# The handshake between the engines that cut the hidden activations and the down projection, for the last expert of the second feed-forward pass

A Trainium2 kernel in raw Bass, reviewed for correctness before it was run.

## The reference

~~~python
import numpy as np
import jax
import jax.numpy as jnp
def _softmax(x, axis=-1):
    return jax.nn.softmax(x, axis=axis)
def _gelu(x):
    return jax.nn.gelu(x, approximate=True)
def _silu(x):
    return jax.nn.silu(x)
def _sigmoid(x):
    return jax.nn.sigmoid(x)
def _layernorm(x, axis=-1, eps=1e-05):
    m = jnp.mean(x, axis=axis, keepdims=True)
    v = jnp.var(x, axis=axis, keepdims=True)
    return (x - m) / jnp.sqrt(v + eps)
def _scatter_add(tgt, idx, src, axis=0):
    return tgt.at[idx].add(src)
def _segment_sum(src, seg, n):
    return jax.ops.segment_sum(src, seg, n)
kernel_name = 'mk_hybrid_d1_jaxref_r8_02353d'
def setup_inputs(seed: int=0):
    np.random.seed(seed)
    _w = jnp.asarray
    def _L0_attn_a_setup():
        import jax, jax.numpy as jnp
        import numpy as np
        B, L, D_MODEL, D_STATE = (8, 512, 128, 64)
        key = jax.random.key(seed)
        k1, k2, k3, k4 = jax.random.split(key, 4)
        u = jax.random.normal(k1, (B, L, D_MODEL), dtype=jnp.float32)
        A_log = jnp.log(jnp.arange(1, D_STATE + 1, dtype=jnp.float32))
        D = jax.random.normal(k2, (D_MODEL,), dtype=jnp.float32)
        C_re = jax.random.normal(k3, (D_MODEL, D_STATE), dtype=jnp.float32)
        C_im = jax.random.normal(k4, (D_MODEL, D_STATE), dtype=jnp.float32)
        log_dt = jnp.log(jnp.full((D_MODEL,), 0.01, dtype=jnp.float32))
        return {'u': u, 'A_log': A_log, 'D': D, 'C_re': C_re, 'C_im': C_im, 'log_dt': log_dt}
    _L0_attn_a_in = _L0_attn_a_setup()
    def _L0_attn_b_setup():
        import math
        import jax, jax.numpy as jnp
        import numpy as np
        N_EMBD = 128
        N_HEAD = 16
        N_QUERY_SETS = 4
        B, T = (8, 128)
        key = jax.random.key(seed)
        kx, kw1, kw2 = jax.random.split(key, 3)
        C = N_EMBD
        x = jax.random.normal(kx, (B, T, C), dtype=jnp.float32)
        W_attn = jax.random.normal(kw1, ((N_QUERY_SETS + 2) * C, C), dtype=jnp.float32) * (1.0 / math.sqrt(C))
        W_proj = jax.random.normal(kw2, (C, N_QUERY_SETS * C), dtype=jnp.float32) * (1.0 / math.sqrt(N_QUERY_SETS * C))
        return {'x': x, 'W_attn': W_attn, 'W_proj': W_proj}
    _L0_attn_b_in = _L0_attn_b_setup()
    def _L0_ffn_setup():
        import jax, jax.numpy as jnp
        import numpy as np
        D_MODEL = 128
        NUM_EXPERTS = 8
        TOP_K = 2
        B, S = (4, 256)
        key = jax.random.key(seed)
        ks = jax.random.split(key, 7)
        scale_in = 1.0 / np.sqrt(D_MODEL)
        scale_hid = 1.0 / np.sqrt(2 * D_MODEL)
        return {'x': jax.random.normal(ks[0], (B, S, D_MODEL), dtype=jnp.float32), 'Wg': jax.random.normal(ks[1], (D_MODEL, NUM_EXPERTS), dtype=jnp.float32) * scale_in, 'bg': jnp.zeros((NUM_EXPERTS,), dtype=jnp.float32), 'W1': jax.random.normal(ks[2], (NUM_EXPERTS, D_MODEL, 2 * D_MODEL), dtype=jnp.float32) * scale_in, 'b1': jnp.zeros((NUM_EXPERTS, 2 * D_MODEL), dtype=jnp.float32), 'W2': jax.random.normal(ks[3], (NUM_EXPERTS, 2 * D_MODEL, D_MODEL), dtype=jnp.float32) * scale_hid, 'b2': jnp.zeros((NUM_EXPERTS, D_MODEL), dtype=jnp.float32)}
    _L0_ffn_in = _L0_ffn_setup()
    _d = {'L0_attn_a_u': _L0_attn_a_in['u'], 'L0_attn_a_A_log': _L0_attn_a_in['A_log'], 'L0_attn_a_D': _L0_attn_a_in['D'], 'L0_attn_a_C_re': _L0_attn_a_in['C_re'], 'L0_attn_a_C_im': _L0_attn_a_in['C_im'], 'L0_attn_a_log_dt': _L0_attn_a_in['log_dt'], 'L0_attn_b_W_attn': _L0_attn_b_in['W_attn'], 'L0_attn_b_W_proj': _L0_attn_b_in['W_proj'], 'L0_ffn_Wg': _L0_ffn_in['Wg'], 'L0_ffn_bg': _L0_ffn_in['bg'], 'L0_ffn_W1': _L0_ffn_in['W1'], 'L0_ffn_b1': _L0_ffn_in['b1'], 'L0_ffn_W2': _L0_ffn_in['W2'], 'L0_ffn_b2': _L0_ffn_in['b2']}
    _x0 = _d['L0_attn_a_u']
    _d['L0_attn_a_u'] = jax.random.normal(jax.random.fold_in(jax.random.key(seed), 1), (16, 256, 128), dtype=_x0.dtype)
    del _x0
    return _d
def reference(L0_attn_a_u, L0_attn_a_A_log, L0_attn_a_D, L0_attn_a_C_re, L0_attn_a_C_im, L0_attn_a_log_dt, L0_attn_b_W_attn, L0_attn_b_W_proj, L0_ffn_Wg, L0_ffn_bg, L0_ffn_W1, L0_ffn_b1, L0_ffn_W2, L0_ffn_b2):
    def _L0_attn_a_ref(u, A_log, D, C_re, C_im, log_dt):
        import jax, jax.numpy as jnp
        import numpy as np
        B, L, D_MODEL, D_STATE = (8, 512, 128, 64)
        L_ = u.shape[1]
        dt = jnp.exp(log_dt)
        A = -jnp.exp(A_log)
        t = jnp.arange(L_, dtype=u.dtype)
        at = dt[:, None, None] * A[None, None, :] * t[None, :, None]
        K = jnp.einsum('mn,mln->ml', C_re, jnp.exp(at))
        u_f = jnp.fft.rfft(u.transpose(0, 2, 1), n=2 * L_)
        k_f = jnp.fft.rfft(K, n=2 * L_)
        y = jnp.fft.irfft(u_f * k_f, n=2 * L_)[..., :L_]
        return y.transpose(0, 2, 1) + u * D
    def _L0_attn_b_ref(x, W_attn, W_proj):
        import math
        import jax, jax.numpy as jnp
        import numpy as np
        N_EMBD = 128
        N_HEAD = 16
        N_QUERY_SETS = 4
        B, T = (8, 128)
        Bz, Tz, C = x.shape
        hd = C // N_HEAD
        scale = 1.0 / math.sqrt(hd)
        qkv = x @ W_attn.T
        parts = jnp.split(qkv, N_QUERY_SETS + 2, axis=-1)
        k = parts[-2].reshape(Bz, Tz, N_HEAD, hd).transpose(0, 2, 1, 3)
        v = parts[-1].reshape(Bz, Tz, N_HEAD, hd).transpose(0, 2, 1, 3)
        causal = jnp.tril(jnp.ones((Tz, Tz), dtype=bool))
        outs = []
        for g in range(N_QUERY_SETS):
            q = parts[g].reshape(Bz, Tz, N_HEAD, hd).transpose(0, 2, 1, 3)
            att = jnp.einsum('bhqd,bhkd->bhqk', q, k) * scale
            att = jnp.where(causal, att, -jnp.inf)
            att = jax.nn.softmax(att, axis=-1)
            y = jnp.einsum('bhqk,bhkd->bhqd', att, v)
            outs.append(y.transpose(0, 2, 1, 3).reshape(Bz, Tz, C))
        combined = jnp.concatenate(outs, axis=-1)
        return combined @ W_proj.T
    def _L0_ffn_ref(x, Wg, bg, W1, b1, W2, b2):
        import jax, jax.numpy as jnp
        import numpy as np
        D_MODEL = 128
        NUM_EXPERTS = 8
        TOP_K = 2
        B, S = (4, 256)
        Bb, Ss, D = x.shape
        E = Wg.shape[1]
        xf = x.reshape(-1, D)
        logits = xf @ Wg + bg
        probs = jax.nn.softmax(logits, axis=-1)
        w, idx = jax.lax.top_k(probs, TOP_K)
        w = w / jnp.sum(w, axis=-1, keepdims=True)
        comb = jnp.sum(jax.nn.one_hot(idx, E, dtype=xf.dtype) * w[..., None], axis=1)
        h = jax.nn.relu(jnp.einsum('nd,edh->enh', xf, W1) + b1[:, None, :])
        y = jnp.einsum('enh,ehd->end', h, W2) + b2[:, None, :]
        out = jnp.einsum('end,ne->nd', y, comb)
        return out.reshape(Bb, Ss, D)
    x = L0_attn_a_u
    x = x + _L0_attn_a_ref(_layernorm(x, axis=-1), L0_attn_a_A_log, L0_attn_a_D, L0_attn_a_C_re, L0_attn_a_C_im, L0_attn_a_log_dt)
    x = x + _L0_ffn_ref(_layernorm(x, axis=-1), L0_ffn_Wg, L0_ffn_bg, L0_ffn_W1, L0_ffn_b1, L0_ffn_W2, L0_ffn_b2)
    x = x + _L0_attn_b_ref(_layernorm(x, axis=-1), L0_attn_b_W_attn, L0_attn_b_W_proj)
    x = x + _L0_ffn_ref(_layernorm(x, axis=-1), L0_ffn_Wg, L0_ffn_bg, L0_ffn_W1, L0_ffn_b1, L0_ffn_W2, L0_ffn_b2)
    return x
_drawn_inputs = setup_inputs
def setup_inputs(seed=0):
    import zlib
    import numpy as np
    out = dict(_drawn_inputs(seed))
    spreads = {'L0_attn_a_log_dt': (-4.605170249938965, 0.2),
     'L0_ffn_bg': (0.0, 0.8),
     'L0_ffn_b1': (0.0, 0.8),
     'L0_ffn_b2': (0.0, 0.8)}
    factors = {}
    for name, (base, spread) in spreads.items():
        noise = np.random.default_rng([zlib.crc32(name.encode()), seed]).standard_normal(out[name].shape)
        drawn = base * np.exp(spread * noise) if base else spread * noise
        out[name] = jnp.asarray(drawn.astype(out[name].dtype))
    for name, factor in factors.items():
        out[name] = (out[name] * factor).astype(out[name].dtype)
    return out
~~~

## The kernel before

This version failed with a semaphore race:

~~~text
SemaphoreRace: DVE (I-8455) increments semaphore 181:low_second_half from 127 to 128 and is not ordered after PE (I-18325)'s wait for it >= 126, which can be met by Pool (I-2308) (incremented it to 126) and also by this update: on hardware the wait may pass after either.
~~~

Parts that the change does not touch are left out, as marked.

~~~python
import math
from contextlib import ExitStack
from dataclasses import dataclass
import numpy as np
import concourse.bass as bass
from concourse import mybir
F32 = mybir.dt.float32
F16 = mybir.dt.float16
U32 = mybir.dt.uint32
I32 = mybir.dt.int32
ALU = mybir.AluOpType
ACT = mybir.ActivationFunctionType
AX_X = mybir.AxisListType.X
P = 128
BATCH, SEQ, D = 16, 256, 128
HALVES = SEQ // P
TILES = BATCH * HALVES
STATES = 64
EXPERTS, HIDDEN = 8, 256
HBLK = HIDDEN // P
HEADS, SETS = 16, 4
HD = D // HEADS
EPS = 1e-5
FREQ = 2 * SEQ
BANK = 512
QUARTER = 64
QUARTERS = SEQ // QUARTER
GROUPS = D // 4
GRIDS = ((0, 8), (8, 16), (16, 32), (32, 48), (48, 64))
CONV_BATCHES = 4
CONV_CHUNKS = BATCH // CONV_BATCHES
CONV_TILES = CONV_BATCHES * HALVES
FFN_TILES = 4
FFN_CHUNKS = TILES // FFN_TILES
CH = FFN_TILES * P
QUADS, LANES = 4, 4
SLOT = 32
SCALE = 1.0 / math.sqrt(HD)
PAIRS = SETS // 2
TILE = 3 * BANK
BOTH = None
STEPS_Q = (((0, 0, 0), (1, 0, 0), (2, 1, BOTH)),
# ... lines 43 to 45 left out
SUMS_Q = ((0, 0, 1), (1, 0, 2), (1, 1, 2), (0, 1, 3))
STEPS_B = 4 * QUADS
PROBS = 7
KEYS, SWAPPED = SETS, SETS + 1
RDEN_MIN, RDEN_MAX = 1e-15, 1e25
MASKED = -1e38
WSCALE = 64.0
W_MIN, W_MAX, B1_MAX = 2.0 ** -3, 2.0 ** 7, 2.0 ** 13
B2_SCALE = 4.0
COMB = FFN_TILES * EXPERTS
COMB_ROWS = 3 * COMB
PRODUCTS = ((0, 0), (0, 1), (1, 0))
HRING = 4
LAG = 2
ROWS = 2 * LANES * HD
# ... lines 61 to 81 left out
def shape_constants():
    forward, taps, inverse = dft_constants()
    k = np.arange(P)[:, None]
    return {
# ... lines 86 to 91 left out
        "c_expert": np.tile(np.arange(EXPERTS, dtype=np.float32), (P, FFN_TILES, 1)),
# ... lines 93 to 96 left out
def build_in(nc, dr, out, ctx):
    def sb(name, shape, dt=F32, of=ctx):
        return of.enter_context(nc.sbuf_tensor(name, shape, dt))
    def sem(name):
        return ctx.enter_context(nc.semaphore(name))
    psum = ctx.enter_context(nc.psum_tensor("psum", [P, 8 * BANK], F32))
# ... lines 103 to 135 left out
    gap, wpair = sb("gap", [P, 2, FFN_TILES]), sb("wpair", [P, 2, 2, FFN_TILES])
    pick = sb("pick", [P, 2, 2, FFN_TILES, EXPERTS])
    comb, comb_y = sb("comb", [P, 2, FFN_TILES, EXPERTS]), sb("comb_y", [P, 2, FFN_TILES, EXPERTS])
    comb_t = sb("comb_t", [EXPERTS, 2, CH])
    comb_parts, comb_rows = sb("comb_parts", [P, 2, 3, COMB], F16), sb("comb_rows", [COMB_ROWS, 2, P], F16)
    with ExitStack() as own:
        tap_cols = sb("tap_in", [P, 2 * 2 * GROUPS + QUARTER + 1], of=own)
        skip_d = sb("skip_d", [1, D], of=own)
        mirror = sb("mirror", [P, BATCH, D], of=own)
        folded = sb("folded", [P, 2, 2, BANK], of=own)
        forward = sb("forward", [P, 4 * P], of=own)
        taps = sb("taps", [P, HALVES, 5 * P], of=own)
        inverse = sb("inverse", [P, 4, SEQ], of=own)
        w1_whole = sb("w1_whole", [P, EXPERTS, HIDDEN], of=own)
        w2_whole = sb("w2_whole", [P, EXPERTS * HBLK, D], of=own)
        b2_whole = sb("b2_whole", [COMB_ROWS, CH], of=own)
        neg_a, dt, z = sb("neg_a", [P, 1], of=own), sb("dt", [P, 2 * GROUPS], of=own), sb("z", [P, 2 * GROUPS], of=own)
        leap = sb("leap", [P, QUARTERS, 2 * GROUPS], of=own)
        powers = sb("powers", [P, 2 * GROUPS, QUARTER], of=own)
        weight = sb("weight", [P, GROUPS, 2, 2, 2, QUARTERS], of=own)
        tap_rows = sb("tap_rows", [P, GROUPS // LANES, 2 * QUARTER], of=own)
        ktap = sb("ktap", [P, HALVES, D], of=own)
        khat = sb("khat", [P, 5, D], of=own)
        prod = sb("prod", [P, 2, 4, BANK], of=own)
        yhat = sb("yhat", [P, 2, 4, BANK], of=own)
    with ExitStack() as own:
        at_x = sb("at_x", [P, 2, 2, SEQ], F16, of=own)
        parts = sb("parts", [P, 2, 2, SETS + 2, SEQ], F16, of=own)
        qstack = sb("qstack", [P, 2, QUADS, SETS, SEQ], F16, of=own)
        kstack = sb("kstack", [P, 2, QUADS, SEQ], F16, of=own)
        vstack = sb("vstack", [P, 2, HALVES, 2 * HD + HEADS * SLOT], of=own)
        with ExitStack() as inner:
            sb("prob_first_steps", [P, 2, TILE], of=inner)
            hidden_first = sb("hidden_first", [P, HRING, HBLK, CH], of=inner)
            hidden_parts_first = sb("hidden_parts_first", [P, HRING, 2, HBLK, CH], F16, of=inner)
        prob = sb("prob", [P, PROBS, TILE], of=own)
        o_tok = sb("o_tok", [P, 2, BANK], of=own)
        o_norm = sb("o_norm", [P, PAIRS, 2 * 2 * LANES, SLOT], of=own)
        rden = sb("rden", [P, 2, QUADS, 2 * 2 * LANES, 2], of=own)
        o_rows = sb("o_rows", [P, PAIRS, HALVES, 2, P], of=own)
    with ExitStack() as own:
        hidden_second = sb("hidden_second", [P, HRING, HBLK, CH], of=own)
        hidden_parts_second = sb("hidden_parts_second", [P, HRING, 2, HBLK, CH], F16, of=own)
    with ExitStack() as own:
        hidden_whole = sb("hidden_whole", [P, HRING, HBLK, CH], of=own)
        gen_w1 = sb("gen_w1", [P, EXPERTS, HIDDEN], of=own)
        gen_w2 = sb("gen_w2", [P, EXPERTS * HBLK, D], of=own)
    with ExitStack() as own:
        gen_xt = sb("gen_xt", [P, SEQ], of=own)
        gen_qk = sb("gen_qk", [P, SETS + 1, SEQ], of=own)
        gen_v = sb("gen_v", [P, HALVES, D], of=own)
        q_h, k_h = sb("gen_q_head", [HD, SETS, SEQ], of=own), sb("gen_k_head", [HD, SEQ], of=own)
        v_h = sb("gen_v_head", [P, HALVES, HD], of=own)
        gen_masked = sb("gen_masked", [P, HALVES, SEQ], of=own)
        raw = sb("gen_scores", [P, SETS, HALVES, SEQ], of=own)
        peak, shift = sb("gen_peak", [P, SETS * HALVES], of=own), sb("gen_shift", [P, SETS * HALVES], of=own)
        weights = sb("gen_weights", [P, SETS * HALVES, SEQ], of=own)
        total, inv_total = sb("gen_total", [P, SETS * HALVES], of=own), sb("gen_inverse", [P, SETS * HALVES], of=own)
        turned_w = sb("gen_turned", [P, SETS, 4 * P], of=own)
        o_h = sb("gen_out", [P, SETS * HALVES, HD], of=own)
        gen_tok, gen_rows = sb("gen_out_tokens", [P, SETS * D], of=own), sb("gen_out_rows", [P, SETS * P], of=own)
    BH = BATCH * HEADS
    kept_x = nc.dram_tensor("kept_x", [P, TILES, D], F32, kind="Internal").ap()
    scratch = nc.dram_tensor("qk_parts", [2, ROWS, QUADS, SETS + 2, SEQ], F16, kind="Internal").ap()
    dq = nc.dram_tensor("gen_q", [BH, SETS, HD, SEQ], F32, kind="Internal").ap()
    dk = nc.dram_tensor("gen_k", [BH, HD, SEQ], F32, kind="Internal").ap()
    dv = nc.dram_tensor("gen_v_rows", [BH, SEQ, HD], F32, kind="Internal").ap()
    do = nc.dram_tensor("gen_o", [BH, SETS, SEQ, HD], F32, kind="Internal").ap()
    x_tiles = dr["L0_attn_a_u"].rearrange("b (h p) m -> p (b h) m", p=P)
    out_tiles = out.rearrange("b (h p) m -> p (b h) m", p=P)
    w1_rows = dr["L0_ffn_W1"].rearrange("e d h -> d e h")
    w2_rows = dr["L0_ffn_W2"].rearrange("e (k p) d -> p (e k) d", p=P)
    s_cols, s_small, s_forward, s_taps, s_inverse, s_w1, s_w2, s_expw, s_attw = (sem(n) for n in (
        "landed_tap_cols", "landed_small", "landed_forward", "landed_taps", "landed_inverse", "landed_w1", "landed_w2",
        "landed_expert_rows", "landed_attn_weights"))
    s_x = [sem(f"landed_x{i}") for i in range(CONV_CHUNKS)]
    s_kept, s_stored = sem("kept_x_stored"), sem("out_stored")
    SMALL, EXPW, ATTW = 2 * 16, 6 * 16, 2 * 16
    @dataclass
    class Norm:
        stats: object
        agg: object
        eps: object
        rstd: object
        out: object
    def new_norm(tag):
        return Norm(*(sem(f"{tag}_{n}") for n in ("bn_stats", "bn_aggr", "var_eps", "rstd", "normed")))
    conv_norm, expert_norm, mixed_norm = new_norm("conv"), new_norm("expert"), new_norm("mixed")
    half_ready = sem("minus_half_set")
    dt_ready, z_ready, leaped, weight_zeroed, weight_ready, gridded, gridded_too, powered, tapped = (sem(n) for n in (
        "neg_a_dt", "z_ready", "leaped", "weight_zeroed", "weight_ready", "gridded", "gridded_by_gpsimd", "powered",
        "tapped"))
    ktap_copied, khat_up, khat_copied = sem("ktap_copied"), sem("khat_up"), sem("khat_copied")
    ktap_moved, skip_added = sem("ktap_moved"), sem("skip_added")
    rows_first, rows_second, taps_turned = sem("first_tap_rows"), sem("second_tap_rows"), sem("taps_turned")
    scaled, high_cut, low_cut, qkv_low = (sem(n) for n in ("weights_scaled", "high_cut", "low_cut", "qkv_low_cut"))
    LOWS = 2 * CONV_CHUNKS
    b2_high, b2_cut = sem("b2_high_cut"), sem("b2_cut")
    transformed, multiplied, combined, inverted, conv_out = (sem(n) for n in (
        "transformed", "multiplied", "combined", "inverted", "conv_out"))
    offset_ready, route_offset, conv_normed, fold_first, summed_up, differed = (sem(n) for n in (
        "offset_ready", "route_offset", "conv_normed_by_scalar", "first_folded", "fold_sums", "fold_differences"))
    xt_up, xt_copied, xt_high, xt_low, logit_up, routed, gap_exp = (sem(n) for n in (
        "xt_up", "xt_copied", "xt_high", "xt_low", "logits_up", "routed", "gap_exp"))
    combt_up, combt_copied, base_up, based = (sem(n) for n in ("comb_t_up", "comb_t_copied", "base_up", "based"))
    last_down, last_accum = sem("last_expert_down"), sem("last_expert_accumulated")
    hid_up, relued, low_first, low_second, down_up, accum = (sem(n) for n in (
        "hidden_up", "relued", "low_first_half", "low_second_half", "down_up", "accumulated"))
    STEPS = 13
    STACK = 2 * 2 * LANES * 16
    ranged, range_up, counted, count_up, judged = (sem(n) for n in (
        "weight_ranged", "weight_range_up", "counted", "count_up", "judged"))
    zeroed, at_up, at_high, at_low, qkv_up, hi_done, lo_done, v_up, v_copied = (sem(n) for n in (
        "v_zeroed", "at_x_up", "at_x_high", "at_x_low", "qkv_up", "qk_high", "qk_low", "v_up", "v_copied"))
    s_parts = [sem(f"parts_stored{i}") for i in range(2)]
    s_stack = [sem(f"stack_landed{i}") for i in range(2)]
    scored, exped, masked, weighed = (sem(n) for n in (
        "scored", "exped", "masked", "weighed"))
    turned, inverted_den, o_normed, rows_up, in_count, projected, attn_done = (sem(n) for n in (
        "out_turned", "den_inverted", "out_normed", "rows_turned", "range_counted", "projected", "attn_done"))
    g_stream, g_weights = sem("gen_stream_landed"), sem("gen_weights_landed")
    g_pe, g_act, g_dve, g_dma = (sem(n) for n in ("gen_tensor", "gen_scalar", "gen_vector", "gen_dma"))
    l_in, l_p, l_v, l_t, l_a, l_out = (sem(n) for n in (
        "loop_loads", "loop_tensor", "loop_vector", "loop_inverse", "loop_scalar", "loop_stores"))
    IN, PEN, VN, AN, OUTN = 16 * (2 + HALVES), 3, 5, 2, 16 * SETS
    @dataclass
    class Experts:
        at: int
        whole: bool
        x: object
        y: object
        hidden: object
        hidden_parts: object
        w1: object
        w2: object
    first = Experts(0, False, stream, mixed, hidden_first, hidden_parts_first, w1, w2)
    second = Experts(FFN_CHUNKS, False, stream, mixed, hidden_second, hidden_parts_second, w1, w2)
    gen_first = Experts(2 * FFN_CHUNKS, True, stream, mixed, hidden_whole, None, gen_w1, gen_w2)
    gen_second = Experts(3 * FFN_CHUNKS, True, stream, mixed, hidden_whole, None, gen_w1, gen_w2)
    def vector_norm_stats(e, norm, i, x, t0, n):
        for t in range(t0, t0 + n):
            last = e.bn_stats(stats[:, t, :], x[:, t, :])
        last.then_inc(norm.stats, 1)
        e.wait_ge(norm.stats, i + 1)
        for t in range(t0, t0 + n):
            last = e.bn_aggr(meanvar[:, t, :], stats[:, t, :])
        last.then_inc(norm.agg, 1)
        vector_norm_eps(e, norm, i, t0, n)
    def vector_norm_eps(e, norm, i, t0, n):
        e.wait_ge(norm.agg, i + 1)
        e.tensor_scalar(vareps[:, t0:t0 + n], meanvar[:, t0:t0 + n, 1], EPS, None, ALU.add).then_inc(norm.eps, 1)
    def gpsimd_norm_rstd(e, norm, i, t0, n):
        e.wait_ge(norm.eps, i + 1)
        e.tensor_tensor(rstd[:, t0:t0 + n], vareps[:, t0:t0 + n], minus_half[:, t0:t0 + n], ALU.pow)\
         .then_inc(norm.rstd, 1)
    def vector_norm_tiles(e, norm, i, x, t0, n):
        e.wait_ge(norm.rstd, i + 1)
        for t in range(t0, t0 + n):
            last = e.tensor_scalar(normed[:, t, :], x[:, t, :], meanvar[:, t, 0:1], rstd[:, t:t + 1],
                                   ALU.subtract, ALU.mult)
        return last
    def vector_norm_out(e, norm, i, x, t0, n):
        vector_norm_tiles(e, norm, i, x, t0, n).then_inc(norm.out, 1)
    def conv_source(t):
        return mirror[:, t // HALVES, :] if t % HALVES else stream[:, t, :]
    def vector_conv_stats(e, ch):
        tiles = range(ch * CONV_TILES, (ch + 1) * CONV_TILES)
        e.wait_ge(s_x[ch], 2 * 16)
        for t in tiles:
            last = e.bn_stats(stats[:, t, :], conv_source(t))
        last.then_inc(conv_norm.stats, 1)
        e.wait_ge(conv_norm.stats, ch + 1)
        for t in tiles:
            last = e.bn_aggr(meanvar[:, t, :], stats[:, t, :])
        last.then_inc(conv_norm.agg, 1)
        vector_norm_eps(e, conv_norm, ch, ch * CONV_TILES, CONV_TILES)
    def gpsimd_conv_rstd(e, ch):
        gpsimd_norm_rstd(e, conv_norm, ch, ch * CONV_TILES, CONV_TILES)
    def vector_conv_offset(e, ch):
        tiles = slice(ch * CONV_TILES, (ch + 1) * CONV_TILES)
        e.wait_ge(conv_norm.rstd, ch + 1)
        e.scalar_tensor_tensor(out=offset[:, tiles], in0=meanvar[:, tiles, 0], scalar=-1.0, in1=rstd[:, tiles],
                               op0=ALU.mult, op1=ALU.mult).then_inc(offset_ready, 1)
    def vector_conv_first(e):
        e.wait_ge(conv_norm.rstd, 1)
        for t in range(CONV_TILES):
            last = e.tensor_scalar(normed[:, t, :], conv_source(t), meanvar[:, t, 0:1], rstd[:, t:t + 1], ALU.subtract,
                                   ALU.mult)
        last.then_inc(conv_norm.out, 1)
        e.wait_ge(conv_norm.out, 1)
        for n, op in enumerate((ALU.add, ALU.subtract)):
            fold(e, 0, n, op).then_inc(fold_first, 1)
    def scalar_conv_normed(e, ch):
        e.wait_ge(offset_ready, ch)
        for t in range(ch * CONV_TILES, (ch + 1) * CONV_TILES):
            last = e.activation(normed[:, t, :], conv_source(t), ACT.Identity, scale=rstd[:, t:t + 1],
                                bias=offset[:, t:t + 1])
        last.then_inc(conv_normed, 1)
    def fold(e, ch, n, op):
        halves = normed[:, ch * CONV_TILES:(ch + 1) * CONV_TILES, :].rearrange("p (b h) m -> p h b m", h=HALVES)
        return e.tensor_tensor(folded[:, ch % 2, n, :].rearrange("p (b m) -> p b m", m=D), halves[:, 0], halves[:, 1], op)
    def wait_to_fold(e, ch):
        e.wait_ge(conv_normed, ch)
        if ch >= 2:
            e.wait_ge(transformed, 4 * (ch - 1))
    def gpsimd_fold(e, ch):
        wait_to_fold(e, ch)
        fold(e, ch, 0, ALU.add).then_inc(summed_up, 1)
    def vector_fold(e, ch):
        wait_to_fold(e, ch)
        fold(e, ch, 1, ALU.subtract).then_inc(differed, 1)
    def sync_loads(e):
        def load_x(i):
# ... lines 349 to 478 left out
    CUTS = [(flat, [cut[:, k].rearrange("p e h -> p (e h)") for k in range(2)])
# ... lines 480 to 495 left out
    def vector_cut_biases(e):
# ... lines 497 to 499 left out
        e.scalar_tensor_tensor(out=b2_parts[low, :], in0=b2_whole[low, :], scalar=B2_SCALE, in1=b2_parts[low, :],
                               op0=ALU.mult, op1=ALU.subtract).then_inc(b2_cut, 1)
    def gpsimd_low_weights(e, i, n):
        flat, (high, low) = CUTS[i]
        share = flat.shape[1] // CONV_CHUNKS
        cols = slice(n * share, (n + 1) * share)
        e.wait_ge(high_cut, i + 1)
        e.tensor_tensor(low[:, cols], flat[:, cols], high[:, cols], ALU.subtract)\
         .then_inc(low_cut if i < 2 else qkv_low, 1)
    FORWARD_ORDER = (0, 2, 1, 3)
# ... lines 510 to 532 left out
    def gpsimd_combine(e, ch):
# ... lines 534 to 536 left out
        for f in range(2):
            e.wait_ge(multiplied, 8 * ch + 4 * f + 2)
            e.tensor_tensor(yhat[:, s, f, :], prod[:, f, 0, :], prod[:, f, 1, :], ALU.subtract).then_inc(combined, 1)
            e.wait_ge(multiplied, 8 * ch + 4 * f + 4)
            e.tensor_tensor(yhat[:, s, 2 + f, :], prod[:, f, 2, :], prod[:, f, 3, :], ALU.add).then_inc(combined, 1)
# ... lines 542 to 608 left out
    def gpsimd_xt_low(e, m, ch):
        s = ch % 2
        e.wait_ge(xt_high, m.at + ch + 1)
        e.tensor_tensor(xt_parts[:, s, 1, :], xt[:, s, :], xt_parts[:, s, 0, :], ALU.subtract).then_inc(xt_low, 1)
    def tensor_logits(e, m, ch):
        n, s = m.at + ch, ch % 2
# ... lines 615 to 623 left out
    def vector_top(e, m, ch):
# ... lines 625 to 636 left out
        last.then_inc(routed, 1)
        e.tensor_tensor(gap[:, s, :], top[:, s, :, 1], top[:, s, :, 0], ALU.subtract).then_inc(routed, 1)
    def scalar_gap(e, m, ch):
        n, s = m.at + ch, ch % 2
# ... lines 641 to 654 left out
                                   top_at[:, s, :, k:k + 1].to_broadcast([P, FFN_TILES, EXPERTS]), ALU.is_equal)
        last.then_inc(routed, 1)
    def vector_comb(e, m, ch):
        n, s = m.at + ch, ch % 2
        at = STEPS * n
        e.wait_ge(routed, at + 8)
        for k in range(2):
            last = e.tensor_tensor(pick[:, s, k], pick[:, s, k],
                                   wpair[:, s, k, :].rearrange("p (t a) -> p t a", a=1).to_broadcast(
                                       [P, FFN_TILES, EXPERTS]), ALU.mult)
        last.then_inc(routed, 1)
        e.wait_ge(routed, at + 9)
        if n >= 2:
            e.wait_ge(accum, EXPERTS * (n - 1))
        e.tensor_tensor(comb[:, s], pick[:, s, 0], pick[:, s, 1], ALU.add).then_inc(routed, 1)
        whole = comb[:, s].rearrange("p t x -> p (t x)")
        e.wait_ge(routed, at + 10)
        e.tensor_copy(comb_parts[:, s, 0:2, :], whole.rearrange("p (a c) -> p a c", a=1).to_broadcast([P, 2, COMB]))\
         .then_inc(routed, 1)
        e.tensor_scalar(comb_y[:, s], comb[:, s], 1.0 if m.whole else 1.0 / WSCALE, None, ALU.mult).then_inc(routed, 1)
        e.wait_ge(routed, at + 11)
        e.tensor_tensor(comb_parts[:, s, 2, :], whole, comb_parts[:, s, 0, :], ALU.subtract).then_inc(routed, 1)
    def vector_combine(e, m, ch):
        vector_pick(e, m, ch)
        vector_comb(e, m, ch)
    def tensor_comb_t(e, m, ch):
        n, s = m.at + ch, ch % 2
        e.wait_ge(routed, STEPS * (n + 1))
        e.wait_ge(xt_copied, n + 1)
        if m.whole:
            for i in range(FFN_TILES):
                last = e.transpose(bank(6)[0:EXPERTS, i * P:(i + 1) * P], comb[:, s, i, :], eye[:])
        else:
            e.wait_ge(xt_high, n + 1)
            last = e.matmul(bank(6)[0:COMB_ROWS, 0:P], comb_parts[:, s].rearrange("p k c -> p (k c)"), eye_half[:],
                            start=True, stop=True)
        last.then_inc(combt_up, 1)
    def scalar_comb_t(e, m, ch):
        n, s = m.at + ch, ch % 2
        e.wait_ge(combt_up, n + 1)
        if n >= 2:
            e.wait_ge(base_up, n - 1)
        if m.whole:
            e.copy(comb_t[:, s, :], bank(6)[0:EXPERTS, :]).then_inc(combt_copied, 1)
        else:
            e.copy(comb_rows[:, s, :], bank(6)[0:COMB_ROWS, 0:P]).then_inc(combt_copied, 1)
    def tensor_base(e, m, ch):
        n, s = m.at + ch, ch % 2
        e.wait_ge(combt_copied, n + 1)
        e.wait_ge(routed, STEPS * n + 1)
        if m.whole:
            for i in range(FFN_TILES):
                last = e.matmul(bias_bank(m, ch)[:, i * P:(i + 1) * P], comb_t[:, s, i * P:(i + 1) * P], b2[:],
                                start=True, stop=True)
        else:
            last = e.matmul(bias_bank(m, ch), comb_rows[:, s, :], b2_parts[:], start=True, stop=True)
        last.then_inc(base_up, 1)
    def vector_base(e, m, ch):
        n, t0 = m.at + ch, ch * FFN_TILES
        e.wait_ge(base_up, n + 1)
        e.wait_ge(routed, STEPS * (n + 1))
        e.scalar_tensor_tensor(out=m.y[:, t0:t0 + FFN_TILES, :], in0=bias_bank(m, ch).rearrange("p (t m) -> p t m", m=D),
                               scalar=1.0 if m.whole else 1.0 / B2_SCALE, in1=m.x[:, t0:t0 + FFN_TILES, :],
                               op0=ALU.mult, op1=ALU.add).then_inc(based, 1)
    def tensor_up(e, m, ch, ex):
        s, i = ch % 2, (m.at + ch) * EXPERTS + ex
        if ex == 0 and not m.whole:
            e.wait_ge(xt_high, m.at + ch + 1)
            e.wait_ge(xt_low, m.at + ch + 1)
        for k in range(HBLK):
            u = HBLK * i + k
            if u >= 4:
                e.wait_ge(relued, u - 3)
            cols = slice(k * P, (k + 1) * P)
            if m.whole:
                e.matmul(bank(u % 4), m.w1[:, ex, cols], xt[:, s, :], start=True, stop=True).then_inc(hid_up, 1)
            else:
                for n, (w_part, x_part) in enumerate(PRODUCTS):
                    last = e.matmul(bank(u % 4), m.w1[:, w_part, ex, cols], xt_parts[:, s, x_part, :],
                                    start=(n == 0), stop=(n == len(PRODUCTS) - 1))
                last.then_inc(hid_up, 1)
    def scalar_relu(e, m, ch, ex):
        i = (m.at + ch) * EXPERTS + ex
        r = i % HRING
        scale = 1.0 if m.whole else 1.0 / WSCALE
        for k in range(HBLK):
            u = HBLK * i + k
            e.wait_ge(hid_up, u + 1)
            if k == 0 and i >= HRING:
                e.wait_ge(down_up, i - HRING + 1)
            bias = b1[:, ex * HBLK + k:ex * HBLK + k + 1]
            last = e.activation(m.hidden[:, r, k, :], bank(u % 4), ACT.Relu, scale=scale, bias=bias)
            if not m.whole:
                last = e.activation(m.hidden_parts[:, r, 0, k, :], bank(u % 4), ACT.Relu, scale=scale, bias=bias)
            last.then_inc(relued, 1)
    def vector_low(e, m, ch, ex):
        i = (m.at + ch) * EXPERTS + ex
        r = i % HRING
        e.wait_ge(relued, HBLK * i + 1)
        e.tensor_tensor(m.hidden_parts[:, r, 1, 0, :], m.hidden[:, r, 0, :], m.hidden_parts[:, r, 0, 0, :],
                        ALU.subtract).then_inc(low_first, 1)
    def vector_low_last(e):
        r = (2 * EXPERTS * FFN_CHUNKS - 1) % HRING
        e.wait_ge(relued, HBLK * 2 * EXPERTS * FFN_CHUNKS)
        e.tensor_tensor(second.hidden_parts[:, r, 1, 1, :], second.hidden[:, r, 1, :],
                        second.hidden_parts[:, r, 0, 1, :], ALU.subtract).then_inc(low_second, 1)
    def gpsimd_low(e, m, ch, ex):
        i = (m.at + ch) * EXPERTS + ex
        r = i % HRING
        e.wait_ge(relued, HBLK * i + 2)
        e.tensor_tensor(m.hidden_parts[:, r, 1, 1, :], m.hidden[:, r, 1, :], m.hidden_parts[:, r, 0, 1, :],
                        ALU.subtract).then_inc(low_second, 1)
    def down_bank(m, i):
        return 7 if m is first and i == EXPERTS * FFN_CHUNKS - 1 else 4 + i % 2
    def is_last(m, ch, ex):
        return m is second and (ch, ex) == (FFN_CHUNKS - 1, EXPERTS - 1)
    def tensor_down(e, m, ch, ex):
        i = (m.at + ch) * EXPERTS + ex
        r, to = i % HRING, bank(down_bank(m, i))
        if m.whole:
            e.wait_ge(relued, HBLK * (i + 1))
            terms = [(m.hidden[:, r, k], m.w2[:, ex * HBLK + k, :]) for k in range(HBLK)]
        else:
            e.wait_ge(low_first, i + 1)
            e.wait_ge(low_second, i + 1)
            terms = [(m.hidden_parts[:, r, h_part, k], m.w2[:, w_part, ex * HBLK + k, :])
                     for k in range(HBLK) for h_part, w_part in PRODUCTS]
        if i >= 2:
            e.wait_ge(accum, i - 1)
        if down_bank(m, i) == 7:
            e.wait_ge(based, FFN_CHUNKS)
        for t in range(FFN_TILES):
            for n, (h_, w_) in enumerate(terms):
                last = e.matmul(to[:, t * P:(t + 1) * P], h_[:, t * P:(t + 1) * P], w_, start=(n == 0),
                                stop=(n == len(terms) - 1))
            if is_last(m, ch, ex) and t + 1 < FFN_TILES:
                last.then_inc(last_down, 1)
        last.then_inc(down_up, 1)
    def vector_accumulate(e, m, ch, ex):
        s, i, t0 = ch % 2, (m.at + ch) * EXPERTS + ex, ch * FFN_TILES
        if not is_last(m, ch, ex):
            e.wait_ge(down_up, i + 1)
        if ex == 0:
            e.wait_ge(based, m.at + ch + 1)
        else:
            e.wait_ge(accum, i)
        for t in range(FFN_TILES):
            if is_last(m, ch, ex) and t + 1 < FFN_TILES:
                e.wait_ge(last_down, t + 1)
            elif is_last(m, ch, ex):
                e.wait_ge(down_up, i + 1)
            last = e.scalar_tensor_tensor(out=m.y[:, t0 + t, :], in0=bank(down_bank(m, i))[:, t * P:(t + 1) * P],
                                          scalar=comb_y[:, s, t, ex:ex + 1], in1=m.y[:, t0 + t, :], op0=ALU.mult,
                                          op1=ALU.add)
            if is_last(m, ch, ex) and t + 1 < FFN_TILES:
                last.then_inc(last_accum, 1)
        last.then_inc(accum, 1)
    def lagging(ch, ex):
        i = ch * EXPERTS + ex - LAG
        return divmod(i, EXPERTS) if i >= 0 else None
    TAIL = [divmod(FFN_CHUNKS * EXPERTS - LAG + i, EXPERTS) for i in range(LAG)]
    def vector_mixed_stats(e, ch):
        e.wait_ge(accum, EXPERTS * (ch + 1))
        vector_norm_stats(e, mixed_norm, ch, mixed, ch * FFN_TILES, FFN_TILES)
    def vector_mixed_normed(e, ch):
        e.wait_ge(xt_up, ch + 1)
        vector_norm_out(e, mixed_norm, ch, mixed, ch * FFN_TILES, FFN_TILES)
    def vector_mixed_normed_half(e, ch, half):
        t0 = ch * FFN_TILES
        if half == 0:
            e.wait_ge(xt_up, ch + 1)
            vector_norm_tiles(e, mixed_norm, ch, mixed, t0, FFN_TILES // 2)
        else:
            vector_norm_out(e, mixed_norm, ch, mixed, t0 + FFN_TILES // 2, FFN_TILES // 2)
    def gpsimd_mixed_rstd(e, ch):
        gpsimd_norm_rstd(e, mixed_norm, ch, ch * FFN_TILES, FFN_TILES)
    RANGE_STEPS = EXPERTS + 3
    def vector_range(e, step):
        if step < EXPERTS:
            for n, part in enumerate((w1[:, 0, step, :],
                                      w2[:, 0, HBLK * step:HBLK * (step + 1), :].rearrange("p k d -> p (k d)"))):
                at = n * EXPERTS + step
                last = e.tensor_reduce(widest[:, at:at + 1], part, AX_X, ALU.max, apply_absolute_value=True)
            last.then_inc(ranged, 1)
        elif step == EXPERTS:
            e.wait_ge(ranged, EXPERTS)
            e.reduce_max(extent[:, 0:2], widest[:].rearrange("p (n e) -> p n e", n=2), AX_X)
            for at, part in ((2, wqkv_parts[:, 0].rearrange("p g d -> p (g d)")), (3, b1[:])):
                last = e.tensor_reduce(extent[:, at:at + 1], part, AX_X, ALU.max, apply_absolute_value=True)
            last.then_inc(ranged, 1)
        elif step == EXPERTS + 1:
            e.wait_ge(range_up, 1)
            e.reduce_max(extents[:], bank(7)[0:1, 0:4 * P].rearrange("a (n p) -> a n p", p=P), AX_X).then_inc(ranged, 1)
        elif step == EXPERTS + 2:
            e.wait_ge(ranged, EXPERTS + 2)
            e.tensor_scalar(within[:, 0:3], extents[:, 0:3], W_MIN * WSCALE, None, ALU.is_ge).then_inc(ranged, 1)
            e.wait_ge(ranged, EXPERTS + 3)
            e.scalar_tensor_tensor(out=within[:, 0:3], in0=extents[:, 0:3], scalar=W_MAX * WSCALE, in1=within[:, 0:3],
                                   op0=ALU.is_le, op1=ALU.mult)
            e.tensor_scalar(within[:, 3:4], extents[:, 3:4], B1_MAX, None, ALU.is_le).then_inc(ranged, 1)
            e.wait_ge(ranged, EXPERTS + 4)
            e.reduce_sum(extents[:, 0:1], within[:], AX_X).then_inc(ranged, 1)
            e.wait_ge(ranged, EXPERTS + 5)
            e.tensor_scalar(bad_weights[:], extents[:, 0:1], 3.5, None, ALU.is_lt).then_inc(ranged, 1)
    def tensor_range(e):
        e.wait_ge(based, 2 * FFN_CHUNKS)
        e.wait_ge(ranged, EXPERTS + 1)
        for n in range(4):
            last = e.transpose(bank(7)[0:1, n * P:(n + 1) * P], extent[:, n:n + 1], eye[:])
        last.then_inc(range_up, 1)
    def at_bank(b):
        return 7 if b == 0 else 6
    def tensor_at_x(e, b):
        e.wait_ge(mixed_norm.out, HALVES * b // FFN_TILES + 1)
        if b == 0:
            e.wait_ge(based, FFN_CHUNKS - 1)
        elif b == 2:
            e.wait_ge(lo_done, 6)
        else:
            e.wait_ge(v_copied, max(1, b - 1))
        for h in range(HALVES):
            last = e.transpose(bank(at_bank(b))[:, h * P:(h + 1) * P], normed[:, HALVES * b + h, :], eye[:])
        last.then_inc(at_up, 1)
    def scalar_at_x_high(e, b):
        e.wait_ge(at_up, b + 1)
        e.copy(at_x[:, b % 2, 0, :], bank(at_bank(b))[:, 0:SEQ]).then_inc(at_high, 1)
    def vector_at_x_high(e, b):
        e.wait_ge(at_up, b + 1)
        e.wait_ge(v_up, b - 1)
        e.tensor_copy(at_x[:, b % 2, 0, :], bank(at_bank(b))[:, 0:SEQ]).then_inc(at_high, 1)
    def vector_at_x_low(e, b):
        e.wait_ge(at_high, b + 1)
        e.tensor_tensor(at_x[:, b % 2, 1, :], bank(at_bank(b))[:, 0:SEQ], at_x[:, b % 2, 0, :], ALU.subtract)\
         .then_inc(at_low, 1)
    def qkv_bank(b, j):
# ... lines 890 to 928 left out
    def vector_qk_low(e, b, j):
        e.wait_ge(hi_done, 3 * b + j + 1)
        high = qk_places(b, j, 0) if j < 2 else parts[:, b % 2, 0, KEYS:KEYS + 1, :].to_broadcast([P, 2, SEQ])
        e.scalar_tensor_tensor(out=qk_places(b, j, 1), in0=qk_source(b, j), scalar=1.0 / WSCALE, in1=high, op0=ALU.mult,
                               op1=ALU.subtract).then_inc(lo_done, 1)
    def sync_stack(e, b):
        s = b % 2
# ... lines 936 to 1423 left out
    STORED = 16 * (FFN_CHUNKS - 1 + FFN_TILES)
    def sync_store_last(e):
        for t in range(FFN_TILES):
            if t + 1 < FFN_TILES:
                e.wait_ge(last_accum, t + 1)
            else:
                e.wait_ge(accum, 2 * EXPERTS * FFN_CHUNKS)
# ... lines 1431 to 1436 left out
    LAST = BATCH * STEPS_B
    STARTS = [divmod(n, STEPS_B) for n in range(LAST)]
# ... lines 1439 to 1524 left out
    MAIN = 2 * FFN_CHUNKS * EXPERTS
    GEN = 3 * FFN_CHUNKS * EXPERTS
    WROTE = 16 * (SETS + 1 + HALVES)
# ... lines 1528 to 1774 left out
OUT_SHAPE = (BATCH, SEQ, D)
def kernel(**inputs):
# ... lines 1777 to 1783 left out
    arrays["tap_cols"] = np.ascontiguousarray(np.concatenate(
        [c_re.reshape(P, 2 * GROUPS), np.broadcast_to(log_dt, c_re.shape).reshape(P, 2 * GROUPS),
         np.tile(np.arange(QUARTER, dtype=np.float32), (P, 1)),
         np.tile(np.asarray(inputs["L0_attn_a_A_log"]), 2)[:, None]], axis=1))
# ... lines 1788 to 1801 left out
    dr = {k: nc.dram_tensor(k, a.shape, mybir.dt.from_np(a.dtype), kind="ExternalInput").ap()
          for k, a in arrays.items()}
    out = nc.dram_tensor("out", OUT_SHAPE, F32, kind="ExternalOutput").ap()
# ... lines 1805 to 1808 left out
~~~

## The change

Each expert's hidden block is split into a high and a low fp16 part. GpSimd cuts the low part of the second half, except for the very last expert, whose cut runs on the Vector engine to shorten the tail. That last cut now has its own semaphore, `low_last`, so `low_second` is counted by GpSimd alone. The down projection waits on `low_last` for the last expert and on `low_second` for every other one.

~~~diff
--- before.py
+++ after.py
@@ -237,9 +237,9 @@
         "offset_ready", "route_offset", "conv_normed_by_scalar", "first_folded", "fold_sums", "fold_differences"))
     xt_up, xt_copied, xt_high, xt_low, logit_up, routed, gap_exp = (sem(n) for n in (
         "xt_up", "xt_copied", "xt_high", "xt_low", "logits_up", "routed", "gap_exp"))
     combt_up, combt_copied, base_up, based = (sem(n) for n in ("comb_t_up", "comb_t_copied", "base_up", "based"))
-    last_down, last_accum = sem("last_expert_down"), sem("last_expert_accumulated")
+    low_last, last_down, last_accum = sem("last_expert_low"), sem("last_expert_down"), sem("last_expert_accumulated")
     hid_up, relued, low_first, low_second, down_up, accum = (sem(n) for n in (
         "hidden_up", "relued", "low_first_half", "low_second_half", "down_up", "accumulated"))
     STEPS = 13
     STACK = 2 * 2 * LANES * 16
@@ -756,9 +756,9 @@
     def vector_low_last(e):
         r = (2 * EXPERTS * FFN_CHUNKS - 1) % HRING
         e.wait_ge(relued, HBLK * 2 * EXPERTS * FFN_CHUNKS)
         e.tensor_tensor(second.hidden_parts[:, r, 1, 1, :], second.hidden[:, r, 1, :],
-                        second.hidden_parts[:, r, 0, 1, :], ALU.subtract).then_inc(low_second, 1)
+                        second.hidden_parts[:, r, 0, 1, :], ALU.subtract).then_inc(low_last, 1)
     def gpsimd_low(e, m, ch, ex):
         i = (m.at + ch) * EXPERTS + ex
         r = i % HRING
         e.wait_ge(relued, HBLK * i + 2)
@@ -775,9 +775,12 @@
             e.wait_ge(relued, HBLK * (i + 1))
             terms = [(m.hidden[:, r, k], m.w2[:, ex * HBLK + k, :]) for k in range(HBLK)]
         else:
             e.wait_ge(low_first, i + 1)
-            e.wait_ge(low_second, i + 1)
+            if is_last(m, ch, ex):
+                e.wait_ge(low_last, 1)
+            else:
+                e.wait_ge(low_second, i + 1)
             terms = [(m.hidden_parts[:, r, h_part, k], m.w2[:, w_part, ex * HBLK + k, :])
                      for k in range(HBLK) for h_part, w_part in PRODUCTS]
         if i >= 2:
             e.wait_ge(accum, i - 1)
~~~

## The check

The check is the build for the chip, then a run in the instruction-level simulator with its race detector on. The run must end, and the outputs must be finite and agree with the reference within bounds. The ways it can end:

A. it passes
B. a data race: two accesses to the same memory (SBUF, PSUM or DRAM) that nothing orders, a PSUM bank conflict among them
C. a semaphore race: a wait that different increments can meet, or an increment or clear that is not ordered with a wait and can change what the wait sees
D. deadlock or hang: instructions wait on each other for ever, whether the build finds the cycle, the simulator stops, or the run times out
E. NaN or inf turns up in an output or on the way
F. wrong values: finite, but they differ from the reference by more than the check allows
G. a read of memory that was never written or still holds another tile's data, or an access out of bounds
H. the build refuses the kernel: no space, an operand or instruction that the hardware rules do not allow, or a check of the builder such as low-precision accumulation
I. the chip stops the program with an error

## The review, before the run

**Counts.** `FFN_CHUNKS` is 32/4 = 8 and `EXPERTS` is 8, so the two main passes run experts i = 0..127.
- The tool message shows Pool's increments reaching 127 and the DVE supplying the 128th. GpSimd therefore already skips i = 127.
- After the change `low_second` has one incrementing engine and ends at 127. `tensor_down` waits for i+1, at most 127 at i = 126, so every wait can be met.
- At i = 127, `is_last(m, ch, ex)` is true only for `second` at (7, 7), and the wait is `e.wait_ge(low_last, 1)`. `vector_low_last` increments it once.
- No wait on `low_second` for 128 remains in the visible code. One in an omitted part would hang.

**The reported race.** The wait for 126 could be met by Pool's 126th increment or by the early DVE increment. With the DVE moved to `low_last`, only Pool's in-order stream can satisfy it. `low_last` has one producer, one increment and one waiter.

**Data behind the new wait.** The last down projection reads `hidden_parts[:, 3, ...]`, since 127 % 4 = 3.
- High parts come from ACT. The DVE waits `relued >= 256` before cutting, so `low_last` carries that order to PE.
- The low half k = 0 is covered by `low_first >= 128`; k = 1 is covered by `low_last`.
- Pool's earlier cuts are no longer waited for here, but PE took `low_second >= 127` in the preceding trip and slot 3 needs nothing from Pool.

**Slot reuse.** The previous user of slot 3 is i = 123. `scalar_relu` for 127 waits `down_up >= 124`, so PE's reads of slot 3 are over. PE had itself waited for Pool's write of that slot. The DVE write follows ACT through `relued`, so WAR and WAW are both ordered.

**Deadlock.** The new wait asks for less than the old one, which needed 127 Pool increments plus the DVE one. The DVE had already reached its cut in the failed run. `tensor_down(127)` needs `accum >= 126`, which is `accumulate(125)`; that waits for `down(125)` and for `accum >= 125`. No cycle appears.

**Tail split.** For the last expert PE raises `last_down` after quarters 0, 1 and 2. The DVE waits 1, 2, 3 and then `down_up >= 128`. `last_accum` reaches 3 and the last store waits `accum >= 128`. These counts match, and each of these semaphores has one producer engine.

**Least trusted place.** In that split all four quarters go to one bank, 4 + 127 % 2 = 5. After `last_down` reaches 1, the DVE reads columns 0..127 while PE writes columns 128..255 of the same bank and partitions. Nothing orders the two.
- The bytes are disjoint, and each quarter's group has finished before the next `start=True` clears bits. The values therefore hold under an address-level model.
- The Trainium skill's PSUM page says such an overlap collides on silicon even at disjoint columns, so a checker working by bank would object.
- The reported stop came before this part of the tail, so that message gives no clearance for it. The split looks like an older, fully integrated feature: `STORED` and `sync_store_last` are built around it. `vector_low_last` does not use `is_last`, which suggests it was added separately.

**Resources.** `low_second` is the 82nd visible semaphore and carries number 181. About 44 more follow in the visible list, so one extra ends near 226, under 256. No SBUF or PSUM is added.

**Numerics.** The arithmetic, operands and products are unchanged; only the signal moved. The accumulation order in `tensor_down` is the same.

**Rest of the run.** Simulation had reached the last experts, so the convolution, attention and most expert trips had gone by without a report. What remains is the tail, the last stores and whatever the omitted schedule does at the end. Shared counters there, such as `s_stored`, are visible only as totals.

Chances: A 0.68, B 0.13, C 0.08, D 0.04, E 0.01, F 0.03, G 0.01, H 0.01, I 0.01.

Forecast: A

## The result

The version failed with a data race.

~~~text
PsumBankConflict: PSUM bank conflict (core 0): DVE READ(psum) and the earlier PE WRITE(psum) both use PSUM bank 5, partitions 0-31, and nothing orders them: the earlier instruction is PE instruction #6391 and engine DVE is only synchronized with PE instructions through #6373. Two engines may not access one 2048-byte PSUM bank within the same 32-partition quadrant at the same time, reads included and whether or not their bytes overlap (here partitions 0-127 on PE and 0-127 on DVE): the bank is one single-ported RAM per partition and the hardware does not arbitrate. On trn2 the NEFF runs to completion and NRT reports TRAINIUM_NC_ERROR_TYPE_PSUM_COLLISION (NRT_EXEC_COMPLETED_WITH_ERR, code 1004), a colliding read can return corrupted data and a colliding Activation or DVE write is mostly dropped; measured for every pairing of a PE write, an Activation read or write and a DVE read or write in one block, clean across quadrants and across banks. Order the two with a semaphore wait, or put them on different banks. (neuron-cc's scheduler fences such pairs, in a pass concourse does not run; Tile serializes the accesses to each PSUM bank.)
Prior Instruction I-18403 :  PE Matmult out=[dt.float32@psum_set+2944:[[4096, 128], [1, 128]]] in=[dt.float16@w2_parts_set+1920:[[4096, 128], [1, 128]], dt.float16@hidden_parts_second_set+8064:[[8192, 128], [1, 128]]] start_tensor_calc=False stop_tensor_calc=True tile_size=(128, 128) tile_position=(0, 0)  update:S[down_up]++1
Current Instruction I-8470 : DVE TensorScalarPtr wait:S[last_expert_down]>=1 out=[dt.float32@mixed_set+3584:[[4096, 128], [1, 128]]] in=[dt.float32@psum_set+2560:[[4096, 128], [1, 128]], dt.float32@comb_y_set+39:[[64, 128], [1, 1]], dt.float32@mixed_set+3584:[[4096, 128], [1, 128]]] op0=AluOpType.mult reverse0=False op1=AluOpType.add reverse1=False apply_transpose=False is_tensor_scalar_addr=False is_scalar_tensor_tensor=True is_tensor_tensor_scan=False negate_second_output=False  update:S[last_expert_accumulated]++1
~~~

## The repair

A later version passed the same check. Against the failing version:

~~~diff
--- before.py
+++ after.py
@@ -762,57 +762,61 @@
         i = (m.at + ch) * EXPERTS + ex
         r = i % HRING
         e.wait_ge(relued, HBLK * i + 2)
         e.tensor_tensor(m.hidden_parts[:, r, 1, 1, :], m.hidden[:, r, 1, :], m.hidden_parts[:, r, 0, 1, :],
                         ALU.subtract).then_inc(low_second, 1)
     def down_bank(m, i):
         return 7 if m is first and i == EXPERTS * FFN_CHUNKS - 1 else 4 + i % 2
     def is_last(m, ch, ex):
         return m is second and (ch, ex) == (FFN_CHUNKS - 1, EXPERTS - 1)
+    def down_place(m, ch, ex, t):
+        if is_last(m, ch, ex):
+            return bank(t)[:, 0:P]
+        return bank(down_bank(m, (m.at + ch) * EXPERTS + ex))[:, t * P:(t + 1) * P]
     def tensor_down(e, m, ch, ex):
         i = (m.at + ch) * EXPERTS + ex
-        r, to = i % HRING, bank(down_bank(m, i))
+        r = i % HRING
         if m.whole:
             e.wait_ge(relued, HBLK * (i + 1))
             terms = [(m.hidden[:, r, k], m.w2[:, ex * HBLK + k, :]) for k in range(HBLK)]
         else:
             e.wait_ge(low_first, i + 1)
             if is_last(m, ch, ex):
                 e.wait_ge(low_last, 1)
             else:
                 e.wait_ge(low_second, i + 1)
             terms = [(m.hidden_parts[:, r, h_part, k], m.w2[:, w_part, ex * HBLK + k, :])
                      for k in range(HBLK) for h_part, w_part in PRODUCTS]
         if i >= 2:
             e.wait_ge(accum, i - 1)
         if down_bank(m, i) == 7:
             e.wait_ge(based, FFN_CHUNKS)
         for t in range(FFN_TILES):
             for n, (h_, w_) in enumerate(terms):
-                last = e.matmul(to[:, t * P:(t + 1) * P], h_[:, t * P:(t + 1) * P], w_, start=(n == 0),
+                last = e.matmul(down_place(m, ch, ex, t), h_[:, t * P:(t + 1) * P], w_, start=(n == 0),
                                 stop=(n == len(terms) - 1))
             if is_last(m, ch, ex) and t + 1 < FFN_TILES:
                 last.then_inc(last_down, 1)
         last.then_inc(down_up, 1)
     def vector_accumulate(e, m, ch, ex):
         s, i, t0 = ch % 2, (m.at + ch) * EXPERTS + ex, ch * FFN_TILES
         if not is_last(m, ch, ex):
             e.wait_ge(down_up, i + 1)
         if ex == 0:
             e.wait_ge(based, m.at + ch + 1)
         else:
             e.wait_ge(accum, i)
         for t in range(FFN_TILES):
             if is_last(m, ch, ex) and t + 1 < FFN_TILES:
                 e.wait_ge(last_down, t + 1)
             elif is_last(m, ch, ex):
                 e.wait_ge(down_up, i + 1)
-            last = e.scalar_tensor_tensor(out=m.y[:, t0 + t, :], in0=bank(down_bank(m, i))[:, t * P:(t + 1) * P],
+            last = e.scalar_tensor_tensor(out=m.y[:, t0 + t, :], in0=down_place(m, ch, ex, t),
                                           scalar=comb_y[:, s, t, ex:ex + 1], in1=m.y[:, t0 + t, :], op0=ALU.mult,
                                           op1=ALU.add)
             if is_last(m, ch, ex) and t + 1 < FFN_TILES:
                 last.then_inc(last_accum, 1)
         last.then_inc(accum, 1)
     def lagging(ch, ex):
         i = ch * EXPERTS + ex - LAG
         return divmod(i, EXPERTS) if i >= 0 else None
     TAIL = [divmod(FFN_CHUNKS * EXPERTS - LAG + i, EXPERTS) for i in range(LAG)]
~~~

## Which parts matter

Each of these was run through the same check:

- the repair without its part at lines 809 to 809 (from `last = e.scalar_tensor_tensor(out=m.y[:, t0 + t, :], in0=bank(down_ban`) of the failing version: passed the check

## Why

The fault lies in the tail split, which the change did not touch. For the last expert, `tensor_down` takes `r, to = i % HRING, bank(down_bank(m, i))`, and 4 + 127 % 2 is bank 5. It writes four quarters into that one bank through `to[:, t * P:(t + 1) * P]`. After quarters 0, 1 and 2 it runs `last.then_inc(last_down, 1)`, so that the Vector engine can start early. `vector_accumulate` answers with `e.wait_ge(last_down, t + 1)` and reads quarter t of the same bank. Nothing orders that read against the later quarters, which PE may still be issuing.

The message's operands confirm the place.
- The DVE reads `psum_set+2560`, which is 5 × 512: quarter 0 of bank 5. It writes `mixed_set+3584`, tile 28, the first tile of chunk 7. Its scalar `comb_y_set+39` is 32 + 7: slot 1, tile 0, expert 7.
- PE writes `psum_set+2944`, which is 2560 + 384: quarter 3. It reads `w2_parts_set+1920`, block 15, which is expert 7's second half, and it increments `down_up`. It is the last matmul of the down projection.
- Each quarter takes `HBLK` × 3 products = 6 matmuls, so quarters 1 to 3 take 18. The DVE is synchronized through #6373 and the conflict is with #6391, exactly 18 later. `last_down >= 1` therefore orders the DVE after quarter 0 and nothing more.

The columns are disjoint, but the rule goes by bank and 32-partition quadrant, and both sides cover partitions 0 to 127.

The new semaphore `low_last` has no part in this. The split stands unchanged in the version before. That version stopped on the semaphore race; this run got past it and met the conflict.

In the repair, `down_place` returns `bank(t)[:, 0:P]` for the last expert, and the matmul writes there. Quarter t then has its own bank, and while the DVE reads bank t, the quarters that PE still has to write go to later banks. This is a cure, not a way around the check.

Banks 0 to 3 hold no unread hidden block by then. The hidden blocks use `bank(u % 4)`, and the last four, u = 252 to 255, are read by ScalarE before `relued` reaches 256. `vector_low_last` waits for that count, and PE waits for `low_last`. Removing the unused `to` changes nothing by itself.

The run of parts shows that the check passes without the change to the DVE's `in0`. The conflict is therefore removed by the write side alone: `down_place` and the matmul's destination.

By the code, that reduced version is still wrong. PE writes banks 0 to 3 while the DVE reads bank 5, where the last visible down projection is that of i = 125, expert 5 of the same chunk. The DVE would add expert 5's product with expert 7's weight. The `in0` line is needed for right values even though the check did not demand it.

Why the values still passed is not settled. The error would reach only rows of the last 4 of 32 tiles, and of those only rows routed to expert 7, since the weight is zero elsewhere. The check's bounds are not shown, and neither are the omitted lines.

## On a chip

Yes, by the Trainium skill's PSUM page: a TensorE write and a VectorE read that overlap in time on one bank and quadrant raise `PSUM_COLLISION`, even at disjoint columns. The run then ends with status 1004, and the colliding read mostly returns wrong data. The code invites the overlap, since up to 18 matmuls into bank 5 remain when the DVE may start; this kernel was not run on a chip.

## The review in hindsight

The review found the fault and chose another letter. Under "Least trusted place" it named bank 5, the DVE reading columns 0..127 while PE writes 128..255, and said "Nothing orders the two." It also said that "a checker working by bank would object."

The step that went wrong is the discount that followed: "The split looks like an older, fully integrated feature". It helps only if integrated code had already passed the detector, which nothing printed shows. The review had itself noted that the earlier stop came before this part of the tail and "gives no clearance for it", so age was no evidence.

The code settled the point. `r, to = i % HRING, bank(down_bank(m, i))` sits outside the loop over t, so all quarters share one bank. The only wait on this down projection before the DVE's first read is `last_down >= 1`, which covers 6 of 24 matmuls. The PSUM page that the review cited gives the rule by bank and quadrant. The suspicion was closed by no line, yet B received 0.13.

The counts were right: `low_second` ends at 127, `low_last` has one producer, and the run did get past the semaphore race.

## What to carry to other kernels

When a consumer is released part-way through a group of matmuls, check the bank and the quadrant as well as the columns: a partial signal orders only the matmuls up to the one that raises it. Pieces that are to overlap in time need different banks or different 32-partition quadrants. When a change removes an early stop, code behind that stop has gained no clearance from it. A pass of the check does not prove that the read address follows the write address: here the check passed with the matmul moved and the read left on the old bank.
